# A change to a kernel

A Trainium2 kernel in raw Bass. Each change is traced through the code before it is run; then its result is given, and at the end why.

## The inputs

From the reference program:

~~~python
kernel_name = 'mk_xattn_ffn_d1_seqx_r8_0f091e'
~~~

The reference program's inputs, by name, type and shape:

~~~text
x: float32 [2, 512, 128]
ctx_1024: float32 [2, 77, 128]
mask_Bx1xSxS2_ik1: int32 [2, 1, 512, 77]
L0_xattn_Wv: float32 [8, 8]
L0_xattn_Wk: float32 [8, 8]
L0_xattn_Wq: float32 [8, 8]
L0_xattn_Wo: float32 [128, 128]
L0_xattn_bo: float32 [128]
L0_ffn_router_w: float32 [8, 128]
L0_ffn_w_fc: float32 [8, 512, 128]
L0_ffn_w_proj: float32 [8, 128, 512]
L0_ffn_shared_fc: float32 [512, 128]
L0_ffn_shared_proj: float32 [128, 512]
~~~

## The kernel

This version passes the check below. Parts that the changes do not touch are left out, as marked.

~~~python
from collections import namedtuple
from contextlib import ExitStack
import concourse.bass as bass
from concourse import mybir
F32 = mybir.dt.float32
F32R = mybir.dt.float32r
BF16 = mybir.dt.bfloat16
I32 = mybir.dt.int32
ALU = mybir.AluOpType
ACT = mybir.ActivationFunctionType
AX_X = mybir.AxisListType.X
P = 128
B, S, D = 2, 512, 128
NT = B * S // P
TB = S // P
H, HD = 16, 8
SK = 77
SKP = 80
UH = H // 2
JH = 4
NU = NT * 2
UPB = TB * 2
CH = UH * SKP // P
NE = 8
NN = NE + 1
FF = 512
FT = FF // P
BPN = B * FT
NB = NN * BPN
LAG = 6
LOOP = (4, 2)
TLAG = 3
PNR = 4
WARM = 9
EPS = 1e-5
MASKED = -1e20
SCALE = 1.0 / float(D) ** 0.5
SMALL = 3 * HD
Net = namedtuple("Net", "n half odd")
def net(n):
    return Net(n, n // 2, n % 2)
def following(m):
    return Net(m.n + 1, m.half + 1 if m.odd else m.half, 1 - m.odd)
def preceding(m):
    return Net(m.n - 1, m.half if m.odd else m.half - 1, 1 - m.odd)
def slot_of(m):
    return 1 - m.odd
def known(m):
    return isinstance(m.n, int)
UNITS = [(n, h) for h in range(B) for n in range(3)] + \
    [(n, h) for n in range(3, NN) for h in range(B)]
BLOCKS = [(net(n), h, f) for n, h in UNITS for f in range(FT)]
EARLY = 3 * BPN
POOL_MORE = (0, 1, 5)
def number(block):
    m, h, f = block
    if known(m):
        return UNITS.index((m.n, h)) * FT + f
    return BPN * m.n + FT * h + f
def back(block, d):
    m, h, f = block
    if known(m):
        return BLOCKS[number(block) - d]
    q = FT * h + f - d
    return (m, q // FT, q % FT) if q >= 0 else (preceding(m), (q + BPN) // FT, (q + BPN) % FT)
def place(block):
    m, h, f = block
    return number(block) % BPN if known(m) else FT * h + f
def on_pool(block):
    m, h, f = block
    return f == FT - 1 or (known(m) and number(block) in POOL_MORE)
def low_count(block):
    m, h, f = block
    if known(m):
        return sum(on_pool(b) == on_pool(block) for b in BLOCKS[:number(block) + 1])
    early = len(POOL_MORE)
    if on_pool(block):
        return early + 2 * m.n + h + 1
    return 3 * (2 * m.n + h) + f + 1 - early
def xs_number(m, h):
    return 2 * h + m.n - 1 if known(m) and m.n < 3 else 2 * (m.n - 1) + h
def xattn_moe(nc, x, ctx_t, mask, small, wo_r, bo, w_all, out):
    ctx = ExitStack()
    with ctx:
        def sb(name, shape, dt):
            return ctx.enter_context(nc.sbuf_tensor(name, shape, dt))
        def sem(name):
            return ctx.enter_context(nc.semaphore(name))
        root_dram = nc.dram_tensor("root_dram", (NE, B * S), F32).ap()
# ... lines 90 to 119 left out
        kq_lo = sb("kq_lo", [P, B, SK], F32R)
        vblk = sb("vblk", [P, B * 2 * CH, P], F32)
        mask_bias = sb("mask_bias", [P, NT, SK], BF16)
        s_max = sb("s_max", [P, 2, UH], F32)
# ... lines 124 to 132 left out
        xn2 = sb("xn2", [P, NT, D], F32)
        xn2_t = sb("xn2_t", [P, B, S], F32)
        x2_hi = sb("x2_hi", [P, B, S], F32R)
        x2_lo = sb("x2_lo", [P, B, S], F32R)
# ... lines 137 to 142 left out
        r_term = sb("r_term", [P, 2, TB, NE], F32)
        half = sb("half", [P, 2, TB], F32)
        root = sb("root", [P, B, TB, NE], F32)
        root_t = sb("root_t", [TB * NE, B, P], F32)
# ... lines 147 to 150 left out
        w_lo_2 = xn_lo[:, :, :].rearrange("p b s -> p (b s)")
        root_b = sb("root_b", [P, 2, B, S], F32)
        xs = sb("xs", [P, B, S], F32)
        xs_hi = sb("xs_hi", [P, B, S], F32R)
        xs_lo = sb("xs_lo", [P, B, S], F32R)
# ... lines 156 to 159 left out
        ps = ctx.enter_context(nc.psum_tensor("ps", [P, 8, 512], F32))
        PROB_BANK = (4, 5)
        Y_BANK = (4, 5)
        PV_BANK, MISC_BANK = 6, 7
        OUT_BANK = (6, 7, 6, 7)
        ROOT_BANK = (6, 7)
        SPREAD_BANK = (5, 6)
        X_BANK = (6, 7, 4, 5)
        x_in = [sem("x_in0"), sem("x_in1")]
        mask_in = [sem("mask_in0"), sem("mask_in1")]
        ctx_in, small_in, wo_in, bo_in = (sem(n) for n in ("ctx_in", "small_in", "wo_in", "bo_in"))
        w_in = [[sem(f"w_in{q}{part}") for part in ("up", "down")] for q in range(2)]
        root_in = [[sem(f"root_in{q}{h}") for h in range(B)] for q in range(2)]
        root_out = [sem("root_out0"), sem("root_out1")]
        out_done = sem("out_done")
        pool_step, dve_step = sem("pool_step"), sem("dve_step")
        ident_ready, const_ready, bd_ready, head_ready = (sem(n) for n in (
            "ident_ready", "const_ready", "bd_ready", "head_ready"))
        bias_ready, xbo_ready, vblk_t_ready = sem("bias_ready"), sem("xbo_ready"), sem("vblk_t_ready")
        var_ready, rstd_ready, xn_ready = sem("var_ready"), sem("rstd_ready"), sem("xn_ready")
        xt_done, xn_hi_done, xn_lo_done = sem("xt_done"), sem("xn_hi_done"), sem("xn_lo_done")
        kv_done, kv_read, kq_done, kq_split, warm_ready = (sem(n) for n in (
            "kv_done", "kv_read", "kq_done", "kq_split", "warm_ready"))
        kblk_ready = [[sem(f"kblk_ready{b}{half}") for half in range(2)] for b in range(B)]
        vt_done, vblk_ready = sem("vt_done"), sem("vblk_ready")
        score_done, max_done, sub_done, exp_done, sum_done, rec_done, norm_done = (sem(n) for n in (
            "score_done", "max_done", "sub_done", "exp_done", "sum_done", "rec_done", "norm_done"))
        pt_done, pt_read, pv_half, attn_read, proj_o = (sem(n) for n in (
            "pt_done", "pt_read", "pv_half", "attn_read", "proj_o"))
        x2_done, xt2_done, xn2_read, x2_hi_done, x2_lo_done = (sem(n) for n in (
            "x2_done", "xt2_done", "xn2_read", "x2_hi_done", "x2_lo_done"))
        logit_done, logit_read, rexp_done, top2_done, root_done, root_t_done, root_t_read = (
            sem(n) for n in ("logit_done", "logit_read", "rexp_done", "top2_done", "root_done",
                             "root_t_done", "root_t_read"))
        spread_done = sem("spread_done")
        w_hi_done = [sem("w_hi_done_up"), sem("w_hi_done_down")]
        w_lo_done = [sem("w_lo_done_up"), sem("w_lo_done_down")]
        xs_first_done = sem("xs_first_done")
        xs_done, xs_hi_done, xs_lo_done = sem("xs_done"), sem("xs_hi_done"), sem("xs_lo_done")
        hid_lo_pool_done = sem("hid_lo_pool_done")
        up_done, relu_done, square_done, hid_hi_done, hid_lo_done, down_done = (sem(n) for n in (
            "up_done", "relu_done", "square_done", "hid_hi_done", "hid_lo_done", "down_done"))
        y_read, y_t_done, y_ready = sem("y_read"), sem("y_t_done"), sem("y_ready")
        def at_least(eng, s, n):
            if not isinstance(n, int) or n > 0:
                eng.wait_ge(s, n)
        def heads_of(bank):
            return ps[:, bank, 0:JH * SK].rearrange("p (j k) -> p j k", k=SK)
        def wait_low(eng, b):
            eng.wait_ge(hid_lo_pool_done if on_pool(b) else hid_lo_done, low_count(b))
        def part_of(part):
            return slice(part * FF, (part + 1) * FF)
        UP, DOWN = 0, 1
        def split_weights(m):
            if known(m) and m.n == 2:
                return w_hi_2, w_lo_2
            return w_hi[:, slot_of(m), :], w_lo[:, slot_of(m), :]
        def split_input(m, h):
            if known(m) and m.n in (0, 2):
                at = h if m.n == 0 else 0
                return x2_hi[:, at, :], x2_lo[:, at, :]
            return xs_hi[:, h, :], xs_lo[:, h, :]
        def run_networks(eng, network):
            first, pairs = LOOP
            for n in range(3, first):
                network(net(n))
            with eng.Fori(0, pairs) as k:
                network(Net(2 * k + first, k + first // 2, 0))
                network(Net(2 * k + first + 1, k + first // 2, 1))
            for n in range(first + 2 * pairs, NN):
                network(net(n))
        def key_blocks(eng, dst, src, b, half):
            heads = slice(half * UH, half * UH + UH)
            eng.wait_ge(kq_split, 2)
            eng.tensor_tensor(dst[:, b, heads, :],
                              src[:, b, :].bitcast(F32).unsqueeze(1).broadcast_to([P, UH, SK]),
                              head_mask[:, heads].unsqueeze(2).broadcast_to([P, UH, SK]), ALU.mult)\
               .then_inc(kblk_ready[b][half], 1)
        block = ctx.enter_context(nc.Block())
        @block.sync
        def _(sp):
            x_v = x.rearrange("(t p) d -> p t d", p=P)
            sp.dma_start(x_sb[:, 0:TB, :], x_v[:, 0:TB, :]).then_inc(x_in[0], 16)
            sp.dma_start(ctx_sb[:, :], ctx_t).then_inc(ctx_in, 16)
            mask_v = mask.rearrange("(t p) k -> p t k", p=P)
            for b in range(B):
                sp.dma_start(mask_sb[:, b * TB:(b + 1) * TB, :], mask_v[:, b * TB:(b + 1) * TB, :])\
                  .then_inc(mask_in[b], 16)
            sp.dma_start(x_sb[:, TB:NT, :], x_v[:, TB:NT, :]).then_inc(x_in[1], 16)
            sp.dma_start(wo_sb[:, :], wo_r).then_inc(wo_in, 16)
            sp.dma_start(bo_sb[:, :], bo.partition_broadcast(P)).then_inc(bo_in, 16)
            def load_w(m, part):
                slot = slot_of(m)
                at_least(sp, w_lo_done[part], m.n - 1)
                sp.dma_start(w_raw[:, slot, part_of(part)], w_all[bass.ds(m.n, 1), :, part_of(part)].rearrange("n p c -> p (n c)"))\
                  .then_inc(w_in[slot][part], 16)
            def load_root(m, h):
                slot = slot_of(m)
                at_least(sp, xs_done, 2 * (m.n - 4) + h + 1)
                row = root_dram[bass.ds(m.n - 1, 1), h * S:(h + 1) * S].rearrange("e s -> (e s)")
                sp.dma_start(root_b[:, slot, h, :], row.partition_broadcast(P))\
                  .then_inc(root_in[slot][h], 16)
            for n in range(4):
                load_w(net(n), UP)
                load_w(net(n), DOWN)
            for h in range(B):
                sp.wait_ge(root_t_read, h + 1)
                sp.dma_start(root_dram.rearrange("e (b t p) -> b t e p", b=B, t=TB)[h, :, :, :],
                             root_t[:, h, :]).then_inc(root_out[h], 16)
                sp.wait_ge(root_out[h], 16)
                for n in (2, 3):
                    load_root(net(n), h)
            def network(m):
                if known(m) and m.n == NN - 1:
                    return
                load_w(following(m), UP)
                for h in range(B):
                    load_root(following(m), h)
                load_w(following(m), DOWN)
            run_networks(sp, network)
            out_v = out.rearrange("(t p) d -> p t d", p=P)
            for i in range(2 * B):
                tiles = slice(i * TB // 2, (i + 1) * TB // 2)
                sp.wait_ge(y_ready, i + 1)
                sp.dma_start(out_v[:, tiles, :], y_out[:, tiles, :]).then_inc(out_done, 16)
            sp.wait_ge(out_done, 16 * 2 * B)
        @block.gpsimd
        def _(pool):
            steps = [0]
            def link(ins):
                steps[0] += 1
                ins.then_inc(pool_step, 1)
                pool.wait_ge(pool_step, steps[0])
# ... lines 293 to 298 left out
            pool.affine_select(out=ident[:, :], in_=ident[:, :], compare_op=ALU.not_equal, fill=1.0,
                               base=0, pattern=[[-1, P]], channel_multiplier=1).then_inc(ident_ready, 1)
            pool.memset(half[:, :, :], 0.5)
            link(pool.memset(minus_half[:, :], -0.5))
            def root_inverse(i, which, g):
                pool.wait_ge(var_ready, i + 1)
                pool.tensor_tensor(rstd[:, which, g * TB:(g + 1) * TB], var_eps[:, which, g * TB:(g + 1) * TB],
                                   minus_half[:, :], ALU.pow).then_inc(rstd_ready, 1)
            def mask_to_bias(first, last):
                pool.wait_ge(mask_in[first // TB], 16)
                pool.tensor_scalar(mask_bias[:, first:last, :], mask_sb[:, first:last, :],
                                   0.0, MASKED, ALU.is_equal, ALU.mult).then_inc(bias_ready, 1)
            pool.wait_ge(ident_ready, 1)
            pool.tensor_copy(ident_bf[:, :], ident[:, :]).then_inc(ident_ready, 1)
# ... lines 313 to 322 left out
            def normalise(k):
                pool.wait_ge(rec_done, k + 1)
                at_least(pool, pt_done, 2 * (k - PNR + 1))
                pool.tensor_tensor(prob_n[:, k % PNR, :, 0:SK], prob[:, k % 2, :, :],
                                   s_rec[:, k % 2, :].unsqueeze(2).broadcast_to([P, UH, SK]),
                                   ALU.mult).then_inc(norm_done, 1)
            def add_bias(b):
                pool.wait_ge(bo_in, 16)
                pool.wait_ge(x_in[b], 16)
                tiles = slice(b * TB, (b + 1) * TB)
                pool.tensor_tensor(x_bo[:, tiles, :], x_sb[:, tiles, :],
                                   bo_sb[:, :].unsqueeze(1).broadcast_to([P, TB, D]), ALU.add)\
                    .then_inc(xbo_ready, 1)
            def v_blocks(b):
                pool.wait_ge(kv_read, 2)
                pool.tensor_tensor(vblk_t[:, b, :, 0:SK], v_t[:, b, :].unsqueeze(1).broadcast_to([P, H, SK]),
                                   head_mask[:, :].unsqueeze(2).broadcast_to([P, H, SK]),
                                   ALU.mult).then_inc(vblk_t_ready, 1)
            def split_lo(m, part):
                at = part_of(part)
                hi, lo = split_weights(m)
                pool.wait_ge(w_hi_done[part], m.n + 1)
                pool.tensor_tensor(lo[:, at], w_raw[:, slot_of(m), at], hi[:, at].bitcast(F32),
                                   ALU.subtract).then_inc(w_lo_done[part], 1)
            for k in range(NU):
                if k == NU - 1:
                    root_inverse(2, 1, 0)
                normalise(k)
                if k == 4:
                    mask_to_bias(TB, NT)
                if k in (5, 8):
                    key_blocks(pool, kblk_lo, kq_lo, 1, k // 8)
                if k in (0, 3):
                    v_blocks(k // 3)
                if k == 12:
                    add_bias(0)
                if k == NU - 1:
                    add_bias(1)
                if k in (8, 9, 10, 11):
                    split_lo(net((k - 8) // 2), k % 2)
            def roots(b):
                pool.wait_ge(top2_done, b + 1)
                link(pool.tensor_tensor(r_w[:, b, :, :], r_w[:, b, :, :], half[:, :, :], ALU.pow))
                link(pool.tensor_tensor(r_term[:, :, :, :], r_sel[:, b, :, :, :],
                                        r_w[:, b, :, :].unsqueeze(3).broadcast_to([P, 2, TB, NE]), ALU.mult))
                pool.tensor_tensor(root[:, b, :, :], r_term[:, 0, :, :], r_term[:, 1, :, :], ALU.add)\
                    .then_inc(root_done, 1)
                pool.wait_ge(root_done, b + 1)
            def scale_x(m, h):
                pool.wait_ge(root_in[slot_of(m)][h], 16 * m.half)
                pool.wait_ge(xs_lo_done, xs_number(preceding(m), h) + 1)
                pool.tensor_tensor(xs[:, h, :], xn2_t[:, h, :], root_b[:, slot_of(m), h, :], ALU.mult)\
                    .then_inc(xs_done, 1)
            def hid_low(b):
                pool.wait_ge(hid_hi_done, number(b) + 1)
                pool.tensor_tensor(hid_lo[:, place(b), :], hid[:, b[2], :], hid_hi[:, place(b), :].bitcast(F32),
                                   ALU.subtract).then_inc(hid_lo_pool_done, 1)
            def x2_low(b):
                pool.wait_ge(x2_hi_done, b + 1)
                pool.tensor_tensor(x2_lo[:, b, :], xn2_t[:, b, :], x2_hi[:, b, :].bitcast(F32), ALU.subtract)\
                    .then_inc(x2_lo_done, 1)
            x2_low(0)
            split_lo(net(2), UP)
            split_lo(net(2), DOWN)
            roots(0)
            hid_low(BLOCKS[0])
            for i in range(1, EARLY - 1):
                if on_pool(BLOCKS[i]):
                    hid_low(BLOCKS[i])
                if i == 3:
                    root_inverse(3, 1, 1)
                    scale_x(net(2), 0)
                if i == 5:
                    x2_low(1)
                if i == 7:
                    roots(1)
                if i == 11:
                    scale_x(net(2), 1)
                if i == 15:
                    scale_x(net(3), 0)
                if i == 18:
                    split_lo(net(3), UP)
            scale_x(net(3), 1)
            def network(m):
                last = known(m) and m.n == NN - 1
                early = known(m) and m.n == 3
                if not last:
                    scale_x(following(m), 0)
                if not early:
                    split_lo(m, DOWN)
                hid_low(back((m, 0, 0), 1))
                if early:
                    split_lo(m, DOWN)
                if not last:
                    split_lo(following(m), UP)
                    scale_x(following(m), 1)
                hid_low((m, 0, FT - 1))
            run_networks(pool, network)
            hid_low(BLOCKS[NB - 1])
        @block.scalar
        def _(act):
            act.dma_start(small_sb[:, :],
                          bass.AP(tensor=small.tensor, offset=0, ap=[[0, H], [SMALL, HD], [1, SMALL]]))\
                .then_inc(small_in, 16)
            act.wait_ge(kv_done, 1)
            act.activation(k_t[:, :], ps[:, PROB_BANK[0], 0:B * SK], ACT.Copy).then_inc(kv_read, 1)
            act.activation(v_t[:, :, :].rearrange("p b k -> p (b k)"),
                           ps[:, PROB_BANK[0], 256:256 + B * SK], ACT.Copy).then_inc(kv_read, 1)
            act.wait_ge(kq_done, 1)
            act.activation(kq_hi[:, :, :], ps[:, PROB_BANK[1], 0:B * SK].rearrange("p (b k) -> p b k", k=SK),
                           ACT.Copy).then_inc(kq_split, 1)
            for t in range(TB):
                act.wait_ge(xt_done, t + 1)
                act.activation(xn_hi[:, 0, t * P:(t + 1) * P], ps[:, X_BANK[t], 0:P], ACT.Copy)\
                    .then_inc(xn_hi_done, 1)
            def spread_keys(dst, src, b, half):
                act.wait_ge(kq_split, 2)
                for head in range(half * UH, half * UH + UH):
                    last = act.activation(dst[:, b, head, :], src[:, b, :].bitcast(F32), ACT.Copy,
                                          scale=head_mask[:, head:head + 1])
                last.then_inc(kblk_ready[b][half], 1)
            spread_keys(kblk_hi, kq_hi, 0, 1)
            spread_keys(kblk_lo, kq_lo, 0, 1)
            def exps(k):
                act.wait_ge(sub_done, k + 1)
                at_least(act, norm_done, k - 1)
                act.activation(prob[:, k % 2, :, :], s_sub[:, k % 2, :, :], ACT.Exp, scale=SCALE)\
                    .then_inc(exp_done, 1)
            def read_transposed(k):
                b, half, qt = k // UPB, k % UPB // TB, k % TB
                if b > 0:
                    act.wait_ge(pv_half, half + 1)
                at = 0
                for i, cnt in enumerate((3, CH - 3)):
                    act.wait_ge(pt_done, 2 * k + i + 1)
                    act.activation(prob_t[:, half, at:at + cnt, qt * P:(qt + 1) * P],
                                   ps[:, PROB_BANK[i], 0:cnt * P].rearrange("p (c q) -> p c q", q=P),
                                   ACT.Copy).then_inc(pt_read, 1)
                    at += cnt
            def read_attn(b):
                act.wait_ge(pv_half, 2 * b + 2)
                if b > 0:
                    act.wait_ge(proj_o, b)
                act.activation(attn_t[:, :], ps[:, PV_BANK, :], ACT.Copy).then_inc(attn_read, 1)
            def read_xn2(b):
                act.wait_ge(xt2_done, TB * (b + 1))
                act.activation(xn2_t[:, b, :], ps[:, MISC_BANK, :], ACT.Copy).then_inc(xn2_read, 1)
            def x2_high(b):
                act.wait_ge(xn2_read, b + 1)
                act.activation(x2_hi[:, b, :], xn2_t[:, b, :], ACT.Copy).then_inc(x2_hi_done, 1)
            def split_hi(m, part):
                slot, at = slot_of(m), part_of(part)
                act.wait_ge(w_in[slot][part], 16 * (m.half + 1))
                if known(m) and m.n == 2:
                    act.wait_ge(score_done, NU)
                elif not known(m) or m.n > 2:
                    before = preceding(preceding(m))
                    act.wait_ge((up_done, down_done)[part], number((before, B - 1, FT - 1)) + 1)
                act.activation(split_weights(m)[0][:, at], w_raw[:, slot, at], ACT.Copy)\
                    .then_inc(w_hi_done[part], 1)
            def router_exp(b):
                act.wait_ge(logit_read, b + 1)
                act.activation(r_exp[:, b, :, :], r_exp[:, b, :, :], ACT.Exp).then_inc(rexp_done, 1)
            for k in range(NU + TLAG):
                if k == NU + TLAG - 1:
                    read_xn2(0)
                if k == 15:
                    read_attn(0)
                if k >= TLAG:
                    read_transposed(k - TLAG)
                if k < NU:
                    exps(k)
                if k in (0, 1):
                    spread_keys(kblk_hi, kq_hi, 1, k)
                if k == 5:
                    act.wait_ge(xt_done, NT)
                    act.activation(xn_hi[:, 1, :], ps[:, PV_BANK, :], ACT.Copy).then_inc(xn_hi_done, 1)
                if 4 <= k < 9:
                    r = k - 4
                    act.wait_ge(vt_done, r + 1)
                    act.activation(vblk[:, 4 * r:4 * r + 4, :],
                                   ps[:, MISC_BANK, :].rearrange("p (c q) -> p c q", q=P), ACT.Copy)\
                        .then_inc(vblk_ready, 1)
                if k in (8, 9, 10, 11):
                    split_hi(net((k - 8) // 2), k % 2)
                if k in (16, 17):
                    split_hi(net(2), k % 2)
            x2_high(0)
            def relu(b):
                i, f = number(b), b[2]
                act.wait_ge(up_done, i + 1)
                at_least(act, square_done, i - 1)
                act.activation(hid_r[:, f % 2, :], ps[:, f, :], ACT.Relu).then_inc(relu_done, 1)
            def square(b):
                i, f = number(b), b[2]
                act.wait_ge(relu_done, i + 1)
                if not isinstance(i, int) or i >= FT:
                    wait_low(act, back(b, FT))
                act.activation(hid[:, f, :], hid_r[:, f % 2, :], ACT.Square).then_inc(square_done, 1)
            def read_root(b):
                act.wait_ge(root_t_done, b + 1)
                act.activation(root_t[:, b, :], ps[0:TB * NE, ROOT_BANK[b], 0:P], ACT.Copy).then_inc(root_t_read, 1)
            router_exp(0)
            read_attn(1)
            for i in range(EARLY):
                if i == FT - 1:
                    read_root(0)
                relu(BLOCKS[i])
                if i not in (0, FT):
                    square(BLOCKS[i - 1])
                if i == FT - 1:
# ... lines 534 to 541 left out
                if i == 19:
                    split_hi(net(3), UP)
            def network(m):
                for h in range(B):
                    for f in range(FT):
                        relu((m, h, f))
                        square(back((m, h, f), 1))
                        if known(m) and m.n == 3 and (h, f) == (0, 3):
                            split_hi(m, DOWN)
                        if not (known(m) and m.n == NN - 1):
                            if (h, f) == (0, 1):
                                split_hi(following(m), UP)
                            if (h, f) == (B - 1, FT - 1):
                                split_hi(following(m), DOWN)
            run_networks(act, network)
            square(BLOCKS[NB - 1])
            for i in range(2 * B):
                h, tokens = i // 2, slice(i % 2 * S // 2, (i % 2 + 1) * S // 2)
                act.wait_ge(down_done, NB if h else NB - FT)
                act.activation(y_t[:, h, tokens], ps[:, Y_BANK[h], tokens], ACT.Copy).then_inc(y_read, 1)
        @block.vector
        def _(dve):
            steps = [0]
            def step(ins):
                steps[0] += 1
                ins.then_inc(dve_step, 1)
            def link(ins):
                step(ins)
                dve.wait_ge(dve_step, steps[0])
            def layer_norm_stats(which, src, g):
                for t in range(g * TB, (g + 1) * TB):
                    last = dve.bn_stats(stats[:, which, t, :], src[:, t, :])
                link(last)
                for t in range(g * TB, (g + 1) * TB):
                    last = dve.bn_aggr(mv[:, which, t, :], stats[:, which, t, :])
                link(last)
                dve.tensor_scalar(var_eps[:, which, g * TB:(g + 1) * TB], mv[:, which, g * TB:(g + 1) * TB, 1],
                                  EPS, None, ALU.add).then_inc(var_ready, 1)
            def layer_norm_apply(i, which, src, dst, g):
                dve.wait_ge(rstd_ready, i + 1)
                for t in range(g * TB, (g + 1) * TB):
                    dve.tensor_scalar(dst[:, t, :], src[:, t, :], mv[:, which, t, 0:1],
                                      rstd[:, which, t:t + 1], ALU.subtract, ALU.mult).then_inc(xn_ready, 1)
            dve.memset(warm[:, :], 0.0).then_inc(warm_ready, 1)
            dve.wait_ge(head_ready, 1)
            dve.wait_ge(small_in, 16)
            for i in range(3):
                dve.tensor_tensor(bd[:, i, :, :],
                                  small_sb[:, i * HD:(i + 1) * HD].unsqueeze(1).broadcast_to([P, H, HD]),
                                  head_mask[:, :].unsqueeze(2).broadcast_to([P, H, HD]),
                                  ALU.mult).then_inc(bd_ready, 1)
            dve.wait_ge(x_in[0], 16)
            layer_norm_stats(0, x_sb, 0)
# ... lines 595 to 603 left out
            def scores_max(k):
                dve.wait_ge(score_done, k + 1)
                dve.tensor_reduce(s_max[:, k % 2, :].rearrange("p (g j) -> p g j", j=JH),
                                  ps[:, 2 * (k % 2):2 * (k % 2) + 2, 0:JH * SK]
                                  .rearrange("p g (j k) -> p g j k", k=SK), AX_X, ALU.max)\
                    .then_inc(max_done, 1)
            def scores_sub(k):
                dve.wait_ge(max_done, k + 1)
                at_least(dve, exp_done, k - 1)
                dve.tensor_tensor(s_sub[:, k % 2, :, :].rearrange("p (g j) k -> p g j k", j=JH),
                                  ps[:, 2 * (k % 2):2 * (k % 2) + 2, 0:JH * SK]
                                  .rearrange("p g (j k) -> p g j k", k=SK),
                                  s_max[:, k % 2, :].rearrange("p (g j) -> p g j", j=JH).unsqueeze(3)
                                  .broadcast_to([P, 2, JH, SK]), ALU.subtract).then_inc(sub_done, 1)
            def probs_sum(k):
                dve.wait_ge(exp_done, k + 1)
                dve.tensor_reduce(s_sum[:, k % 2, :], prob[:, k % 2, :, :], AX_X, ALU.add).then_inc(sum_done, 1)
            def probs_rec(k):
                dve.wait_ge(sum_done, k + 1)
                at_least(dve, norm_done, k - 1)
                dve.reciprocal(s_rec[:, k % 2, :], s_sum[:, k % 2, :]).then_inc(rec_done, 1)
            def residual(b):
                dve.wait_ge(proj_o, b + 1)
                dve.wait_ge(xbo_ready, b + 1)
                dve.tensor_tensor(x2[:, b * TB:(b + 1) * TB, :],
                                  ps[:, MISC_BANK, :].rearrange("p (t d) -> p t d", d=D),
                                  x_bo[:, b * TB:(b + 1) * TB, :], ALU.add).then_inc(x2_done, 1)
                dve.wait_ge(x2_done, b + 1)
# ... lines 632 to 653 left out
            def router_sub(b):
                dve.wait_ge(logit_done, b + 1)
                logits = ps[:, (MISC_BANK, PV_BANK)[b], 0:TB * NE].rearrange("p (t e) -> p t e", e=NE)
                link(dve.tensor_reduce(r_s[:, 0, :], logits, AX_X, ALU.max))
                dve.tensor_tensor(r_exp[:, b, :, :], logits,
                                  r_s[:, 0, :].unsqueeze(2).broadcast_to([P, TB, NE]), ALU.subtract)\
                    .then_inc(logit_read, 1)
            def over_experts(a):
                return a.unsqueeze(2).broadcast_to([P, TB, NE])
            order = prio[:, :].unsqueeze(1).broadcast_to([P, TB, NE])
            def router_first(b):
                dve.wait_ge(rexp_done, b + 1)
                link(dve.tensor_reduce(r_s[:, 0, :], r_exp[:, b, :, :], AX_X, ALU.add))
                step(dve.tensor_reduce(r_s[:, 5, :], r_exp[:, b, :, :], AX_X, ALU.max))
                link(dve.reciprocal(r_s[:, 1, :], r_s[:, 0, :]))
                step(dve.tensor_tensor(r_p[:, :, :], r_exp[:, b, :, :], over_experts(r_s[:, 1, :]), ALU.mult))
                link(dve.tensor_tensor(r_s[:, 2, :], r_s[:, 5, :], r_s[:, 1, :], ALU.mult))
                link(dve.tensor_tensor(r_a[:, :, :], r_p[:, :, :], over_experts(r_s[:, 2, :]), ALU.is_equal))
                link(dve.tensor_tensor(r_a[:, :, :], r_a[:, :, :], order, ALU.mult))
                link(dve.tensor_reduce(r_s[:, 4, :], r_a[:, :, :], AX_X, ALU.max))
            def router_second(b):
                link(dve.tensor_tensor(r_sel[:, b, 0, :, :], r_a[:, :, :], over_experts(r_s[:, 4, :]), ALU.is_equal))
                link(dve.scalar_tensor_tensor(r_a[:, :, :], r_sel[:, b, 0, :, :], -2.0, r_p[:, :, :],
                                              ALU.mult, ALU.add))
                link(dve.tensor_reduce(r_s[:, 3, :], r_a[:, :, :], AX_X, ALU.max))
            def router_weight(b):
                step(dve.tensor_tensor(r_a[:, :, :], r_a[:, :, :], over_experts(r_s[:, 3, :]), ALU.is_equal))
                link(dve.tensor_tensor(r_s[:, 6, :], r_s[:, 2, :], r_s[:, 3, :], ALU.add))
                step(dve.tensor_tensor(r_a[:, :, :], r_a[:, :, :], order, ALU.mult))
                link(dve.tensor_scalar(r_s[:, 6, :], r_s[:, 6, :], 1e-9, None, ALU.max))
                step(dve.tensor_reduce(r_s[:, 5, :], r_a[:, :, :], AX_X, ALU.max))
                link(dve.reciprocal(r_s[:, 7, :], r_s[:, 6, :]))
                step(dve.tensor_tensor(r_sel[:, b, 1, :, :], r_a[:, :, :], over_experts(r_s[:, 5, :]), ALU.is_equal))
                dve.wait_ge(dve_step, steps[0])
                dve.tensor_tensor(r_w[:, b, :, :], r_s[:, 2:4, :],
                                  r_s[:, 7, :].unsqueeze(1).broadcast_to([P, 2, TB]), ALU.mult)\
                   .then_inc(top2_done, 1)
            def hid_high(b):
                i = number(b)
                dve.wait_ge(square_done, i + 1)
                at_least(dve, down_done, i - BPN + 1)
                dve.tensor_copy(hid_hi[:, place(b), :], hid[:, b[2], :]).then_inc(hid_hi_done, 1)
            def hid_low(b):
                dve.wait_ge(hid_hi_done, number(b) + 1)
                dve.tensor_tensor(hid_lo[:, place(b), :], hid[:, b[2], :], hid_hi[:, place(b), :].bitcast(F32),
                                  ALU.subtract).then_inc(hid_lo_done, 1)
            def split_xs(m, h):
                if known(m) and m.n == 1:
                    dve.wait_ge(xs_first_done, h + 1)
                else:
                    dve.wait_ge(xs_done, 2 * (m.n - 2) + h + 1)
                if known(m) and m.n == 2:
                    dve.wait_ge(up_done, number((net(2 * h), 0, FT - 1)) + 1)
                elif known(m) and m.n == 3:
                    dve.wait_ge(up_done, number((net(1), h, FT - 1)) + 1)
                elif not known(m) or m.n > 3:
                    dve.wait_ge(up_done, number((preceding(m), h, FT - 1)) + 1)
                hi, lo = split_input(m, h)
                dve.tensor_copy(hi, xs[:, h, :]).then_inc(xs_hi_done, 1)
                dve.wait_ge(xs_hi_done, xs_number(m, h) + 1)
                dve.tensor_tensor(lo, xs[:, h, :], hi.bitcast(F32), ALU.subtract)\
                    .then_inc(xs_lo_done, 1)
            def scale_x_first(h):
                dve.wait_ge(spread_done, h + 1)
                dve.tensor_tensor(xs[:, h, :], xn2_t[:, h, :], ps[:, SPREAD_BANK[h], :], ALU.mult)\
                    .then_inc(xs_first_done, 1)
                split_xs(net(1), h)
            dve.wait_ge(const_ready, 1)
            router_sub(0)
            router_first(0)
            router_second(0)
            router_weight(0)
            residual(1)
            def hidden(b, prev):
                hid_high(b)
                if prev is not None and not on_pool(prev):
                    hid_low(prev)
            for i in range(EARLY):
                hidden(BLOCKS[i], BLOCKS[i - 1] if i else None)
                if i == 0:
                    scale_x_first(0)
                if i == 3:
                    layer_norm_stats(1, x2, 1)
                    layer_norm_apply(3, 1, x2, xn2, 1)
                if i == 4:
                    split_xs(net(2), 0)
                if i == 5:
                    router_sub(1)
                if i == 6:
                    router_first(1)
                    router_second(1)
                if i == 7:
                    router_weight(1)
                if i == 12:
                    scale_x_first(1)
                if i == 16:
                    split_xs(net(2), 1)
                if i == 19:
                    split_xs(net(3), 0)
                if i == 23:
                    split_xs(net(3), 1)
            def network(m):
                for h in range(B):
                    for f in range(FT):
                        hidden((m, h, f), back((m, h, f), 1))
                        if f == FT - 1 and not (known(m) and m.n == NN - 1):
                            split_xs(following(m), h)
            run_networks(dve, network)
            for i in range(2 * B):
                tiles = slice(i * TB // 2, (i + 1) * TB // 2)
                dve.wait_ge(y_t_done, i + 1)
                dve.tensor_tensor(y_out[:, tiles, :],
# ... lines 766 to 768 left out
        def _(pe):
            def three(out_ap, w, wl, m, ml, start, stop):
                pe.matmul(out_ap, lhsT=w, rhs=m, start=start, stop=False)
                pe.matmul(out_ap, lhsT=w, rhs=ml, start=False, stop=False)
                return pe.matmul(out_ap, lhsT=wl, rhs=m, start=False, stop=stop)
            pe.wait_ge(warm_ready, 1)
            def keep_warm(count):
                for _ in range(count):
                    pe.matmul(ps[:, 3, :], lhsT=warm[:, 0:P], rhs=warm[:, :], start=True, stop=True)
# ... lines 778 to 780 left out
            def bd_of(i):
                return bd[:, i, :, :].rearrange("p h e -> p (h e)")
# ... lines 783 to 788 left out
            def transpose_x(i, src, g, bank, done):
                for t in range(TB):
                    pe.wait_ge(xn_ready, TB * i + t + 1)
                    pe.transpose(ps[:, bank, t * P:(t + 1) * P], src[:, g * TB + t, :], ident[:, :])\
                        .then_inc(done, 1)
            pe.wait_ge(ident_ready, 1)
            for t in range(TB):
# ... lines 796 to 800 left out
                pe.transpose(ps[:, X_BANK[t], 0:P], xn[:, t, :], ident[:, :]).then_inc(xt_done, 1)
                keep_warm(1 if t < TB - 1 else 3)
            pe.wait_ge(ident_ready, 2)
            pe.wait_ge(bias_ready, 1)
            def scores(k):
                b, half, qt = k // UPB, k % UPB // TB, k % TB
                if k < TB:
                    pe.wait_ge(xn_lo_done, k + 1)
                if qt == 0:
                    pe.wait_ge(kblk_ready[b][half], 2)
                if k == 1:
                    pe.wait_ge(bias_ready, 2)
                if k == UPB:
                    pe.wait_ge(bias_ready, 3)
                if k == UPB:
                    pe.wait_ge(xn_lo_done, TB + 1)
                at_least(pe, sub_done, k - 1)
                for i in range(2):
                    g = 2 * half + i
                    dst = heads_of(2 * (k % 2) + i)
                    q = slice(qt * P, (qt + 1) * P)
# ... lines 822 to 828 left out
            def transpose_probs(k):
                pe.wait_ge(norm_done, k + 1)
                pe.wait_ge(const_ready, 3)
                at_least(pe, pt_read, 2 * k)
                rows = prob_n[:, k % PNR, :, :].rearrange("p h k -> p (h k)")
                for c in range(CH):
                    i, at = (0, c) if c < 3 else (1, c - 3)
                    ins = pe.transpose(ps[:, PROB_BANK[i], at * P:(at + 1) * P],
                                       rows[:, c * P:(c + 1) * P], ident[:, :])
                    if c in (2, CH - 1):
                        ins.then_inc(pt_done, 1)
            def pv(b, c):
                half = c // CH
                if c % CH == 0:
                    pe.wait_ge(pt_read, 2 * (UPB * b + TB * (half + 1)))
                    if b > 0 and c == 0:
                        pe.wait_ge(attn_read, b)
                pe.wait_ge(vblk_ready, (b * 2 * CH + c) // 4 + 1)
                ins = pe.matmul(ps[:, PV_BANK, :], lhsT=vblk[:, b * 2 * CH + c, :],
                                rhs=prob_t[:, half, c % CH, :], start=(c == 0), stop=(c == 2 * CH - 1))
                if c % CH == CH - 1:
                    ins.then_inc(pv_half, 1)
            def project_out(b):
                pe.wait_ge(attn_read, b + 1)
                if b == 0:
                    pe.wait_ge(wo_in, 16)
                    pe.wait_ge(vblk_ready, 5)
                else:
                    pe.wait_ge(logit_read, b)
                for t in range(TB):
                    last = pe.matmul(ps[:, MISC_BANK, t * P:(t + 1) * P], lhsT=attn_t[:, t * P:(t + 1) * P],
                                     rhs=wo_sb[:, 0:D], start=True, stop=True)
                last.then_inc(proj_o, 1)
# ... lines 862 to 864 left out
            for k in range(NU + TLAG):
# ... lines 866 to 871 left out
                if 4 <= k < 9:
# ... lines 873 to 881 left out
                    for j in range(4):
                        c = 4 * r + j
                        last = pe.transpose(ps[:, MISC_BANK, j * P:(j + 1) * P], flat[:, c * P:(c + 1) * P],
                                            ident[:, :])
                    last.then_inc(vt_done, 1)
                if k == 15:
                    project_out(0)
# ... lines 889 to 897 left out
            def logits(b):
                pe.wait_ge(xn2_read, b + 1)
                if b == 1:
                    pe.wait_ge(root_t_read, 1)
                for t in range(TB):
                    last = pe.matmul(ps[:, (MISC_BANK, PV_BANK)[b], t * NE:(t + 1) * NE], lhsT=xn2_t[:, b, t * P:(t + 1) * P],
                                     rhs=wo_sb[:, D:D + NE], start=True, stop=True)
                last.then_inc(logit_done, 1)
            def transpose_root(b):
                pe.wait_ge(root_done, b + 1)
                if b == 0:
                    pe.wait_ge(attn_read, 2)
                else:
                    pe.wait_ge(xn2_read, 2)
                pe.transpose(ps[0:TB * NE, ROOT_BANK[b], 0:P], root[:, b, :, :].rearrange("p t e -> p (t e)"),
                             ident[:, :]).then_inc(root_t_done, 1)
            def spread_root(b):
                if b == 0:
                    pe.wait_ge(pt_read, 2 * NU)
                else:
                    pe.wait_ge(logit_read, 2)
                pe.wait_ge(root_done, b + 1)
                for t in range(TB):
                    last = pe.transpose(ps[:, SPREAD_BANK[b], t * P:(t + 1) * P],
                                        root[:, b, t, 0:1].broadcast_to([P, P]), ident[:, :])
                last.then_inc(spread_done, 1)
            def up(b):
# ... lines 925 to 933 left out
                if f == 0:
                    if first:
                        pe.wait_ge(x2_lo_done, h + 1)
                    else:
                        pe.wait_ge(xs_lo_done, xs_number(m, h) + 1)
                hi, lo = split_input(m, h)
                w = slice(f * P, (f + 1) * P)
                three(ps[:, f, :], w_h[:, w], w_l[:, w], hi, lo, True, True)\
                    .then_inc(up_done, 1)
            def down(b):
# ... lines 944 to 946 left out
                if known(m) and m.n == 0 and f == 0:
                    if h == 0:
                        pe.wait_ge(pt_read, 2 * NU)
                    else:
                        pe.wait_ge(xs_first_done, 1)
                if h == 0 and f == 0:
                    pe.wait_ge(w_lo_done[DOWN], m.n + 1)
# ... lines 954 to 980 left out
            def network(m):
                for h in range(B):
                    for f in range(FT):
                        up((m, h, f))
                        down(back((m, h, f), LAG))
# ... lines 986 to 996 left out
def kernel(x, ctx_1024, mask_Bx1xSxS2_ik1, L0_xattn_Wv, L0_xattn_Wk, L0_xattn_Wq, L0_xattn_Wo, L0_xattn_bo,
# ... lines 998 to 1016 left out
    for name, a in arrays.items():
        arrays[name] = a = np.ascontiguousarray(a)
        args.append(nc.dram_tensor(name, a.shape, mybir.dt.from_np(a.dtype), kind="ExternalInput").ap())
    args.append(nc.dram_tensor("out", (B * S, D), F32, kind="ExternalOutput").ap())
# ... lines 1021 to 1024 left out
~~~

## The check

Each version is built for the chip and then run in the instruction-level simulator with its race detector on. The run must end, and the outputs must be finite and agree with the reference within bounds. A version can fail by a data race, a semaphore race, a deadlock, NaN or inf, wrong values, a read of memory that it has not written, or a refusal by the build. The simulator fills memory that was never written with NaN and refuses most reads of bytes that still belong to an earlier tile.

## Change 1, to the kernel above

~~~diff
--- before.py
+++ after.py
@@ -194,7 +194,7 @@
         spread_done = sem("spread_done")
         w_hi_done = [sem("w_hi_done_up"), sem("w_hi_done_down")]
         w_lo_done = [sem("w_lo_done_up"), sem("w_lo_done_down")]
-        xs_first_done = sem("xs_first_done")
+        xs_first_done, xs_second_done = sem("xs_first_done"), sem("xs_second_done")
         xs_done, xs_hi_done, xs_lo_done = sem("xs_done"), sem("xs_hi_done"), sem("xs_lo_done")
         hid_lo_pool_done = sem("hid_lo_pool_done")
         up_done, relu_done, square_done, hid_hi_done, hid_lo_done, down_done = (sem(n) for n in (
@@ -235,6 +235,11 @@
                               src[:, b, :].bitcast(F32).unsqueeze(1).broadcast_to([P, UH, SK]),
                               head_mask[:, heads].unsqueeze(2).broadcast_to([P, UH, SK]), ALU.mult)\
                .then_inc(kblk_ready[b][half], 1)
+        def scale_x(eng, m, h):
+            eng.wait_ge(root_in[slot_of(m)][h], 16 * m.half)
+            eng.wait_ge(xs_lo_done, xs_number(preceding(m), h) + 1)
+            eng.tensor_tensor(xs[:, h, :], xn2_t[:, h, :], root_b[:, slot_of(m), h, :], ALU.mult)\
+               .then_inc(xs_second_done if known(m) and m.n == 2 else xs_done, 1)
         block = ctx.enter_context(nc.Block())
         @block.sync
         def _(sp):
@@ -255,7 +260,10 @@
                   .then_inc(w_in[slot][part], 16)
             def load_root(m, h):
                 slot = slot_of(m)
-                at_least(sp, xs_done, 2 * (m.n - 4) + h + 1)
+                if known(m) and m.n == 4:
+                    sp.wait_ge(xs_second_done, h + 1)
+                elif not known(m) or m.n > 4:
+                    sp.wait_ge(xs_done, 2 * (m.n - 5) + h + 1)
                 row = root_dram[bass.ds(m.n - 1, 1), h * S:(h + 1) * S].rearrange("e s -> (e s)")
                 sp.dma_start(root_b[:, slot, h, :], row.partition_broadcast(P))\
                   .then_inc(root_in[slot][h], 16)
@@ -344,16 +352,17 @@
                 pool.wait_ge(w_hi_done[part], m.n + 1)
                 pool.tensor_tensor(lo[:, at], w_raw[:, slot_of(m), at], hi[:, at].bitcast(F32),
                                    ALU.subtract).then_inc(w_lo_done[part], 1)
+            v_blocks(0)
             for k in range(NU):
                 if k == NU - 1:
                     root_inverse(2, 1, 0)
                 normalise(k)
                 if k == 4:
                     mask_to_bias(TB, NT)
-                if k in (5, 8):
+                if k in (3, 8):
                     key_blocks(pool, kblk_lo, kq_lo, 1, k // 8)
-                if k in (0, 3):
-                    v_blocks(k // 3)
+                if k == 0:
+                    v_blocks(1)
                 if k == 12:
                     add_bias(0)
                 if k == NU - 1:
@@ -368,11 +377,6 @@
                 pool.tensor_tensor(root[:, b, :, :], r_term[:, 0, :, :], r_term[:, 1, :, :], ALU.add)\
                     .then_inc(root_done, 1)
                 pool.wait_ge(root_done, b + 1)
-            def scale_x(m, h):
-                pool.wait_ge(root_in[slot_of(m)][h], 16 * m.half)
-                pool.wait_ge(xs_lo_done, xs_number(preceding(m), h) + 1)
-                pool.tensor_tensor(xs[:, h, :], xn2_t[:, h, :], root_b[:, slot_of(m), h, :], ALU.mult)\
-                    .then_inc(xs_done, 1)
             def hid_low(b):
                 pool.wait_ge(hid_hi_done, number(b) + 1)
                 pool.tensor_tensor(hid_lo[:, place(b), :], hid[:, b[2], :], hid_hi[:, place(b), :].bitcast(F32),
@@ -391,23 +395,20 @@
                     hid_low(BLOCKS[i])
                 if i == 3:
                     root_inverse(3, 1, 1)
-                    scale_x(net(2), 0)
                 if i == 5:
                     x2_low(1)
                 if i == 7:
                     roots(1)
-                if i == 11:
-                    scale_x(net(2), 1)
                 if i == 15:
-                    scale_x(net(3), 0)
+                    scale_x(pool, net(3), 0)
                 if i == 18:
                     split_lo(net(3), UP)
-            scale_x(net(3), 1)
+            scale_x(pool, net(3), 1)
             def network(m):
                 last = known(m) and m.n == NN - 1
                 early = known(m) and m.n == 3
                 if not last:
-                    scale_x(following(m), 0)
+                    scale_x(pool, following(m), 0)
                 if not early:
                     split_lo(m, DOWN)
                 hid_low(back((m, 0, 0), 1))
@@ -415,7 +416,7 @@
                     split_lo(m, DOWN)
                 if not last:
                     split_lo(following(m), UP)
-                    scale_x(following(m), 1)
+                    scale_x(pool, following(m), 1)
                 hid_low((m, 0, FT - 1))
             run_networks(pool, network)
             hid_low(BLOCKS[NB - 1])
@@ -490,6 +491,12 @@
                     read_attn(0)
                 if k >= TLAG:
                     read_transposed(k - TLAG)
+                if 4 <= k < 9:
+                    r = k - 4
+                    act.wait_ge(vt_done, r + 1)
+                    act.activation(vblk[:, 4 * r:4 * r + 4, :],
+                                   ps[:, MISC_BANK, :].rearrange("p (c q) -> p c q", q=P), ACT.Copy)\
+                        .then_inc(vblk_ready, 1)
                 if k < NU:
                     exps(k)
                 if k in (0, 1):
@@ -497,12 +504,6 @@
                 if k == 5:
                     act.wait_ge(xt_done, NT)
                     act.activation(xn_hi[:, 1, :], ps[:, PV_BANK, :], ACT.Copy).then_inc(xn_hi_done, 1)
-                if 4 <= k < 9:
-                    r = k - 4
-                    act.wait_ge(vt_done, r + 1)
-                    act.activation(vblk[:, 4 * r:4 * r + 4, :],
-                                   ps[:, MISC_BANK, :].rearrange("p (c q) -> p c q", q=P), ACT.Copy)\
-                        .then_inc(vblk_ready, 1)
                 if k in (8, 9, 10, 11):
                     split_hi(net((k - 8) // 2), k % 2)
                 if k in (16, 17):
@@ -697,22 +698,29 @@
                 dve.wait_ge(hid_hi_done, number(b) + 1)
                 dve.tensor_tensor(hid_lo[:, place(b), :], hid[:, b[2], :], hid_hi[:, place(b), :].bitcast(F32),
                                   ALU.subtract).then_inc(hid_lo_done, 1)
-            def split_xs(m, h):
+            def xs_high(m, h):
                 if known(m) and m.n == 1:
                     dve.wait_ge(xs_first_done, h + 1)
+                elif known(m) and m.n == 2:
+                    dve.wait_ge(xs_second_done, h + 1)
                 else:
-                    dve.wait_ge(xs_done, 2 * (m.n - 2) + h + 1)
+                    dve.wait_ge(xs_done, 2 * (m.n - 3) + h + 1)
                 if known(m) and m.n == 2:
                     dve.wait_ge(up_done, number((net(2 * h), 0, FT - 1)) + 1)
                 elif known(m) and m.n == 3:
                     dve.wait_ge(up_done, number((net(1), h, FT - 1)) + 1)
                 elif not known(m) or m.n > 3:
                     dve.wait_ge(up_done, number((preceding(m), h, FT - 1)) + 1)
+                hi, _ = split_input(m, h)
+                dve.tensor_copy(hi, xs[:, h, :]).then_inc(xs_hi_done, 1)
+            def xs_low(m, h):
                 hi, lo = split_input(m, h)
-                dve.tensor_copy(hi, xs[:, h, :]).then_inc(xs_hi_done, 1)
                 dve.wait_ge(xs_hi_done, xs_number(m, h) + 1)
                 dve.tensor_tensor(lo, xs[:, h, :], hi.bitcast(F32), ALU.subtract)\
                     .then_inc(xs_lo_done, 1)
+            def split_xs(m, h):
+                xs_high(m, h)
+                xs_low(m, h)
             def scale_x_first(h):
                 dve.wait_ge(spread_done, h + 1)
                 dve.tensor_tensor(xs[:, h, :], xn2_t[:, h, :], ps[:, SPREAD_BANK[h], :], ALU.mult)\
@@ -734,9 +742,10 @@
                     scale_x_first(0)
                 if i == 3:
                     layer_norm_stats(1, x2, 1)
+                    scale_x(dve, net(2), 0)
+                    xs_high(net(2), 0)
                     layer_norm_apply(3, 1, x2, xn2, 1)
-                if i == 4:
-                    split_xs(net(2), 0)
+                    xs_low(net(2), 0)
                 if i == 5:
                     router_sub(1)
                 if i == 6:
@@ -747,6 +756,7 @@
                 if i == 12:
                     scale_x_first(1)
                 if i == 16:
+                    scale_x(dve, net(2), 1)
                     split_xs(net(2), 1)
                 if i == 19:
                     split_xs(net(3), 0)
~~~

### Trace

1. The diff in order.
   - A new semaphore, `xs_second_done`.
   - `scale_x(eng, m, h)` is shared between engines. Net 2 counts on `xs_second_done`, other nets on `xs_done`.
   - SP `load_root` waits are renumbered (`root_b`).
   - Pool: `v_blocks(0)` goes before the loop and `v_blocks(1)` to k=0 (`vblk_t`, `vblk_t_ready`). `key_blocks` for batch 1, half 0 moves from k=5 to k=3 (`kblk_lo`).
   - Pool loses `scale_x` of net 2 and keeps the later ones.
   - ACT: the `vblk` copy out of `MISC_BANK` (bank 7) moves before `exps(k)`.
   - DVE: `split_xs` becomes `xs_high` and `xs_low`, with renumbered waits. At i=3 and i=16 DVE scales net 2 itself.

2. Semaphore renumbering. `xs_done` is now raised only by Pool, from net 3 on: net 3 gives 1 and 2, net 4 gives 3 and 4. `xs_high` waits `2 * (m.n - 3) + h + 1`: net 3 gives 1, 2; net 4 gives 3, 4; net 8 gives 11, 12. Pool's order is h=0 then h=1 for each net, including `following(m)` in the loop, so each value names one increment. `xs_second_done` gets 1 at i=3 and 2 at i=16, both from DVE, and h=0 and h=1 wait for exactly those. The counts agree.

3. Can SP overwrite `root_b` too early? Nets 2 and 3 fill slots 1 and 0 for the first time with no wait, as the old expression also gave zero or less. Net 4 refills slot 1, last read by net 2: `sp.wait_ge(xs_second_done, h + 1)`. Net 5 refills slot 0, last read by net 3: 2*0+h+1 = 1, 2. Net 8 refills slot 1, read by net 6: 2*3+h+1 = 7, 8, and net 6 raises 2*(6-3)+h+1 = 7, 8. In the dynamic loop `following(m)` starts at 5, so the symbolic branch never needs the net 4 case; net 4 comes from the known `net(3)` trip. No refill passes its reader.

4. DVE at i=3. `scale_x(dve, net(2), 0)` waits `root_in[1][0] >= 16` (half 1) and `xs_lo_done >= xs_number(net(1), 0) + 1` = 1. The second comes from `scale_x_first(0)` at i=0, which also put the last reads of `xs[:, 0, :]` before that count. For the first: SP waits `root_t_read` 1, stores, waits `root_out`, then loads net 2. ACT runs `read_root(0)` at its i=3 before `relu(BLOCKS[3])`, and DVE has already passed `hidden(BLOCKS[3])`, which needs `square_done` 4. So the transposed root has been read. SP's remaining waits, `w_lo_done` up to 2, come from Pool at k=8 to 11. DVE waits for nothing behind itself.

5. Are the operands of that multiply written and visible? `xn2_t[:, 0, :]` was written by ACT, and DVE already read it at i=0 through the chain behind `spread_done`. `root_b` is covered by the full 16 of its own semaphore, which the Trainium skill's DMA page gives as the point where all data has landed. Both inputs are fp32 SBUF and start at partition 0, so the two-input quadrant hazard is absent.

6. `xs_high(net(2), 0)` then waits `xs_second_done` 1, an explicit wait that closes the same-engine read-after-write, and `up_done` 4. It writes `x2_hi[:, 0, :]`; net 0 half 0 finished reading there at `up_done` 4, and Pool's `x2_low(0)` finished before `up` could start, by `x2_lo_done`. `layer_norm_apply` touches `xn2` only. `xs_low` waits `xs_hi_done` 2, and `xs_number(net(2), 0) + 1` is 2. `layer_norm_apply(3, ...)` needs `rstd_ready` 4 from Pool's i=3, which needs only `hid_hi_done` 4 and `var_ready`, both already issued by DVE. There is no cycle.

7. DVE at i=16. `scale_x(dve, net(2), 1)` needs `xs_lo_done` 3: the order is net 1 h0, net 2 h0, net 1 h1 (i=12), which makes 3. `root_in[1][1]` depends on `roots(1)`, at Pool's i=7 after DVE's `router_weight(1)`, then on the `read_root(1)` call in left-out ACT lines. The old DVE reached the same dependency at the same i through `xs_done` 2, so its position relative to those lines is unchanged. `up_done` 12 for net 2 h0 lies behind block 16.

8. Pool after losing net 2. At i=15 `scale_x(pool, net(3), 0)` waits `xs_lo_done` 2, which follows DVE's write and both reads of `xs[:, 0, :]`; h=1 waits 4, after i=16. The cross-engine overwrite of `xs` is therefore ordered. `xn2_t` for h=1 reached Pool earlier in `x2_low(1)`.

9. Pool `v_blocks(0)` before the loop: does it lose a wait that `normalise(0)` supplied? It reads `v_t` behind `kv_read` 2. It reads `head_mask`, and ACT's `kv_read` follows `kv_done`; the key/value products use `bd`, which DVE built after `head_ready`, as the names and printed accessors suggest, though the matmul lines are left out. Any initialisation of `vblk_t` padding is in left-out lines and is not guessed at. `kv_read` does not need the Pool loop, so no wait is circular. `vblk_t_ready` still counts batch 0 then 1.

10. `key_blocks` at k=3: 3 // 8 = 0, at k=8: 1, the same halves as before. Its `kq_split` 2 wait is internal, and `kblk_ready[1][0]` is still raised twice, once by ACT and once by Pool, with consumers asking for 2. Earlier completion only helps `scores(8)`.

11. ACT copies `vblk` before `exps(k)`: can PE need `exps(k)` first? At k=4 ACT has issued exps 0 to 3 and `read_transposed(1)`, then waits `vt_done` 1. `scores(4)` needs `sub_done` 3, whose sub needs `exp_done` 1. A transposition that PE could have placed before the vt group is bounded by `at_least(pe, pt_read, 2 * k)`: with reads up to 1 done it reaches at most index 2, needing `norm_done` 3 and exp 2. At k=8 the same gives index 6 and exp 6, with exps through 7 issued; `scores(8)` needs `sub_done` 7. `xn_hi` for batch 1 is issued at ACT k=5, after vt r=1, while batch 1's first score is k=8. The left-out PE and DVE loop lines fix the exact order, but these bounds leave slack. Bank 7 accesses keep their `vt_done` and `vblk_ready` pairing.

12. Weighing. No printed line shows an unordered access or a circular wait. The riskiest new access is DVE's read of `root_b` slot 1 and write of `xs` at i=3, closed by `root_in[1][0]` at 16 and `xs_lo_done` at 1, with SP's refill held by `xs_second_done`. Remaining doubt lies in the left-out loop lines around the moved ACT copy and the early `v_blocks`. The forecast is a pass.

Verdict before the run: it passes the check (chance of passing: 90 in 100).

### Result

The version passed the check.

## Why change 1 passed

A near version failed with a semaphore race:

~~~text
SemaphoreRace: SP (I-86) waits for semaphore $175 xs_done >= 2, which can be met by Pool (I-324) (incremented it to 2) and also by DVE (I-1533) (incremented it to 3): on hardware the wait may pass after either.
~~~

From that version to this one:

~~~diff
--- before.py
+++ after.py
@@ -195,5 +195,5 @@
         w_hi_done = [sem("w_hi_done_up"), sem("w_hi_done_down")]
         w_lo_done = [sem("w_lo_done_up"), sem("w_lo_done_down")]
-        xs_first_done = sem("xs_first_done")
+        xs_first_done, xs_second_done = sem("xs_first_done"), sem("xs_second_done")
         xs_done, xs_hi_done, xs_lo_done = sem("xs_done"), sem("xs_hi_done"), sem("xs_lo_done")
         hid_lo_pool_done = sem("hid_lo_pool_done")
@@ -240,5 +240,5 @@
             eng.wait_ge(xs_lo_done, xs_number(preceding(m), h) + 1)
             eng.tensor_tensor(xs[:, h, :], xn2_t[:, h, :], root_b[:, slot_of(m), h, :], ALU.mult)\
-               .then_inc(xs_done, 1)
+               .then_inc(xs_second_done if known(m) and m.n == 2 else xs_done, 1)
         block = ctx.enter_context(nc.Block())
         @block.sync
@@ -261,5 +261,8 @@
             def load_root(m, h):
                 slot = slot_of(m)
-                at_least(sp, xs_done, 2 * (m.n - 4) + h + 1)
+                if known(m) and m.n == 4:
+                    sp.wait_ge(xs_second_done, h + 1)
+                elif not known(m) or m.n > 4:
+                    sp.wait_ge(xs_done, 2 * (m.n - 5) + h + 1)
                 row = root_dram[bass.ds(m.n - 1, 1), h * S:(h + 1) * S].rearrange("e s -> (e s)")
                 sp.dma_start(root_b[:, slot, h, :], row.partition_broadcast(P))\
@@ -699,6 +702,8 @@
                 if known(m) and m.n == 1:
                     dve.wait_ge(xs_first_done, h + 1)
+                elif known(m) and m.n == 2:
+                    dve.wait_ge(xs_second_done, h + 1)
                 else:
-                    dve.wait_ge(xs_done, 2 * (m.n - 2) + h + 1)
+                    dve.wait_ge(xs_done, 2 * (m.n - 3) + h + 1)
                 if known(m) and m.n == 2:
                     dve.wait_ge(up_done, number((net(2 * h), 0, FT - 1)) + 1)
~~~

The change moves the net 2 scaling to DVE while Pool keeps net 3 onward, so two engines could raise one counter. `.then_inc(xs_second_done if known(m) and m.n == 2 else xs_done, 1)` keeps them apart: `xs_done` is raised only by Pool, `xs_second_done` only by DVE.

The near version kept `.then_inc(xs_done, 1)` for both. Pool's `scale_x(pool, net(3), 0)` waits `xs_lo_done` 2, which DVE reaches at i=3, while DVE's `scale_x(dve, net(2), 1)` comes at i=16. Nothing orders those two increments. The message reports Pool raising `xs_done` to 2 and DVE raising it to 3, either of which can meet SP's wait for 2. By the old expression `2 * (m.n - 4) + h + 1`, that wait is likely the net 4, h=1 load, which refills `root_b` slot 1, the half DVE still has to read. Passing on Pool's increment would allow that overwrite (not run).

The passing version waits `xs_second_done, h + 1` there, and the later waits drop by two: `2 * (m.n - 5) + h + 1` and `2 * (m.n - 3) + h + 1`. The kernel before change 1 was safe because Pool alone raised `xs_done`, in program order. The message shows a case of the rule that an increment which a wait does not count, but which can meet the wait in place of one that it counts, races when it is ordered neither after the wait nor after the increments that the wait counts.

On a chip. No chip run of this version is shown, and a pass in the simulator leaves that open.

The trace in hindsight. The forecast was right. Step 2 decided it: `xs_done` "is now raised only by Pool", so "each value names one increment"; step 3 carried that to SP's refill, where net 4 waits `xs_second_done` 1 and 2, and net 8 waits 7 and 8. The near version's message confirms this as the fragile place. In step 6, "touches `xn2` only" holds for writes alone, since `layer_norm_apply` also reads `x2`, `mv` and `rstd`, none of which the moved lines write. Step 9 rested partly on names and on left-out lines, step 7 on the left-out `read_root(1)` call, and step 11 on the left-out loop order in PE and DVE. The pass settles those doubts for the simulator only: the early `v_blocks(0)` and the ACT copy placed before `exps(k)` caused no fault there.

To carry over. When part of a counted job moves to another engine, check, for every wait on the shared counter, that each increment it does not count is ordered after the wait or after the increments it counts; if the moved part gets its own semaphore, recount every remaining wait, including those guarding buffer refills.
